# A change to a kernel

A Trainium2 kernel in raw Bass. Each change is traced through the code before it is run; then its result is given, and at the end why.

## The inputs

From the reference program:

~~~python
kernel_name = 'mk_conv_preact_d2_conv_nchw32_r4_d6d470'
~~~

The reference program's inputs, by name, type and shape:

~~~text
x: float32 [8, 32, 64, 64]
L0_conv_W_ih_f: float32 [64, 32]
L0_conv_W_hh_f: float32 [64, 16]
L0_conv_b_ih_f: float32 [64]
L0_conv_b_hh_f: float32 [64]
L0_conv_W_ih_b: float32 [64, 32]
L0_conv_W_hh_b: float32 [64, 16]
L0_conv_b_ih_b: float32 [64]
L0_conv_b_hh_b: float32 [64]
L0_conv_W_lin: float32 [32, 32]
L0_conv_b_lin: float32 [32]
L1_conv_conv_w: float32 [32, 32, 3, 3]
L1_conv_conv_b: float32 [32]
L1_conv_offx_dw_w: float32 [32, 1, 3, 3]
L1_conv_offx_dw_b: float32 [32]
L1_conv_offx_bn_g: float32 [32]
L1_conv_offx_bn_b: float32 [32]
L1_conv_offx_pw_w: float32 [9, 32, 1, 1]
L1_conv_offx_pw_b: float32 [9]
L1_conv_offy_dw_w: float32 [32, 1, 3, 3]
L1_conv_offy_dw_b: float32 [32]
L1_conv_offy_bn_g: float32 [32]
L1_conv_offy_bn_b: float32 [32]
L1_conv_offy_pw_w: float32 [9, 32, 1, 1]
L1_conv_offy_pw_b: float32 [9]
L1_conv_dscx_w: float32 [32, 32, 9]
L1_conv_dscy_w: float32 [32, 32, 9]
L1_conv_fus_w: float32 [32, 96, 1, 1]
L1_conv_fus_bn_g: float32 [32]
L1_conv_fus_bn_b: float32 [32]
~~~

## The kernel

This version passes the check below. Parts that the changes do not touch are left out, as marked.

~~~python
import concourse.bass as bass
from concourse import mybir
from contextlib import ExitStack
F32 = mybir.dt.float32
BF16 = mybir.dt.bfloat16
P = 128
Q = 4
C = 32
S = 64
PIX = S * S
L = 2 * PIX
HID = 16
K = 9
SEQ = 2 * S
ROWS = 8
CH = ROWS * S
NCH = L // CH
PAD = S + 2
PARTS = 3
# ... lines 20 to 34 stand in the diff
    ds = bass.ds
    ctx = ExitStack()
    with ctx:
        def sb(name, shape, dt=F32):
            return ctx.enter_context(nc.sbuf_tensor(name, shape, dt))
        def sem(name):
            return ctx.enter_context(nc.semaphore(name))
        xs = sb("xs", [P, L])
        img = sb("img", [P, 2 * PAD * PAD])
        seq = sb("seq", [P, (S + 1) * SEQ])
        wide = sb("wide", [P, 2 * L])
        offs = sb("offs", [P, 2 * L], BF16)
        wc = sb("wc", [P, 2, K * C])
        vecs = sb("vecs", [P, NVEC])
# ... lines 49 to 60 stand in the diff
        acc = seq[:, 0:L]
        accv = acc.rearrange("p (b h w) -> p b h w", b=2, h=S)
        o = 0
        def region(n):
            nonlocal o
            o += n
            return wide[:, o - n:o]
        wx_s = region(2 * 4 * P).rearrange("p (d g m) -> p d g m", d=2, g=4)
        whh_s = region(4 * P).rearrange("p (g m) -> p g m", g=4)
        wlin_s = region(2 * P).rearrange("p (d m) -> p d m", d=2)
        gb_f = region(2 * P)[0:12, :].rearrange("p (a m) -> p a m", a=2)
        gb_r = region(P)[0:12, :]
        gb_1 = region(P // 2)[0:12, :].bitcast(BF16)
        gb_2 = region(P // 2)[0:12, :].bitcast(BF16)
        gb_b = region(P // 2)[0:12, :].bitcast(BF16)
        gi_b = region(CH // 2)[0:12, :].bitcast(BF16)
        gc = region(2 * P)
        sif = region(2 * P)
        prod = region(2 * P)
        so = region(P)
        tc_ = region(P)
        dsc_s = region(2 * K * P)[0:C, :].rearrange("p (a k m) -> p a k m", a=2, k=K)
        f23_s = region(3 * C)[0:C, :].rearrange("p (a m) -> p a m", a=3)
        assert o <= 2 * L
        h_x = wide[:, 0:L]
        h_y = wide[:, L:2 * L]
        hxv = h_x.rearrange("p (b h w) -> p b h w", b=2, h=S)
# ... lines 88 to 98 stand in the diff
        of = offs[:, :].bitcast(F32)
# ... lines 100 to 108 stand in the diff
        xg_ready = sem("xg_ready"); gb_ready = sem("gb_ready")
        gif_ready = sem("gif_ready"); o_ready = sem("o_ready"); sif_ready = sem("sif_ready")
        prod_ready = sem("prod_ready"); c_ready = sem("c_ready"); tc_ready = sem("tc_ready")
        h_ready = sem("h_ready"); lin_ready = sem("lin_ready"); x1_ready = sem("x1_ready")
        fuse_mm = sem("fuse_mm"); zeroed = sem("zeroed"); fuse_ev = sem("fuse_ev"); pool_chain = sem("pool_chain")
# ... lines 114 to 136 stand in the diff
            for q in range(Q):
                for b in range(2):
                    sp.dma_start(xv[C * q:C * q + C, b], x[2 * q + b]).then_inc(x_in, 16)
# ... lines 140 to 148 stand in the diff
                for q in range(Q):
                    sp.dma_start(out[2 * q + b, :, h0:h0 + 16, :],
                                 fin.rearrange("p (b h w) -> p b h w", b=2, h=S)[C * q:C * q + C, b, h0:h0 + 16]
                                 ).then_inc(stored, 16)
            sp.wait_ge(stored, 16 * 8 * Q)
        @block.gpsimd
        def _(pool):
            chain = [0]
            def step(ins):
# ... lines 158 to 180 stand in the diff
                    s_ = slice(C * q, C * q + C)
                    w3 = wc[s_, a, :].rearrange("p (k o) -> p k o", k=K)
                    nc.gpsimd.tensor_copy(wm[s_, a, q, 0:P].rearrange("p (k o) -> p k o", k=4), w3[:, 0:8:2, :])
                    nc.gpsimd.tensor_copy(wm[s_, a, q, P:2 * P].rearrange("p (k o) -> p k o", k=4), w3[:, 1:8:2, :])
# ... lines 185 to 214 stand in the diff
            act.wait_ge(fuse_mm, 3)
# ... lines 216 to 222 stand in the diff
            norm_sqrt(GN1, 2)
            def gates(s, par, wait):
                act.wait_ge(gif_ready, wait)
                nc.scalar.activation(sif, ps[2 * par][:, P:3 * P], ACT.Sigmoid)
                nc.scalar.activation(gc[:, 0:P], ps[2 * par][:, 0:P], ACT.Tanh).then_inc(sif_ready, 1)
                act.wait_ge(o_ready, wait)
                nc.scalar.activation(so, ps[2 * par + 1][:, 0:P], ACT.Sigmoid)
                act.wait_ge(c_ready, wait)
                nc.scalar.activation(tc_, gc[:, P:2 * P], ACT.Tanh).then_inc(tc_ready, 1)
            with act.Fori(0, S // 2) as it:
                for par in range(2):
                    gates(None, par, it * 2 + (par + 1))
            norm_sqrt(GN2, 2)
            nc.scalar.nop().then_inc(conv_ev, 2)
            with act.Fori(0, NCH // 2) as it:
                for par in range(2):
# ... lines 239 to 244 stand in the diff
                for n in range(4):
# ... lines 246 to 268 stand in the diff
                v = ds(c * (L // 8), L // 8)
                nc.scalar.activation(fin[:, v], acc[:, v], ACT.Relu, bias=coef[:, BNF, 1, 0:1],
                                     scale=coef[:, BNF, 0, 0:1]).then_inc(fin_relu, 1)
        @block.vector
        def _(dve):
            chain = [0]
            def step(ins):
                chain[0] += 1
                ins.then_inc(link, 1)
                dve.wait_ge(link, chain[0])
            def norm(i, n, eps, gamma, beta):
                v = nc.vector
                m, var = mv[:, 0:n, 0], mv[:, 0:n, 1]
                t = [nt[:, j, 0:n] for j in range(8)]
                sc, sh = coef[:, i, 0, 0:n], coef[:, i, 1, 0:n]
                gm, gv = ps[NORM_BANK][:, 0:n], ps[NORM_BANK][:, 8:8 + n]
# ... lines 285 to 288 left out
                step(v.tensor_tensor(t[1], t[1], t[1], ALU.mult))
                v.tensor_tensor(t[1], t[1], var, ALU.add).then_inc(dev_in, 1)
                dve.wait_ge(var_out, i + 1)
                v.tensor_scalar(t[2], gv, float(eps), None, ALU.add).then_inc(sqrt_in, 1)
# ... lines 293 to 307 left out
            def stats_of(src, b):
                for r in range(NCH // 2):
                    n = b * (NCH // 2) + r
                    last = nc.vector.bn_stats(stats[:, n, :], src(b, r))
                return last
            def aggregate(n):
                for j in range(n):
                    k = NCH // n
                    last = nc.vector.bn_aggr(mv[:, j, :], stats[:, j * k:(j + 1) * k, :])
                step(last)
            flat = lambda t: (lambda b, r: t[:, b * PIX + r * CH:b * PIX + (r + 1) * CH])
            dve.wait_ge(x_in, 16 * 2 * Q)
# ... lines 320 to 324 left out
            for b in range(2):
                nc.vector.tensor_scalar(xg[:, b], xv[:, b], coef[:, GN1, 0, b:b + 1], coef[:, GN1, 1, b:b + 1],
                                        ALU.mult, ALU.add).then_inc(xg_ready, 1)
            dve.wait_ge(lstm_in, 16 * 5)
# ... lines 329 to 332 left out
            nc.vector.scalar_tensor_tensor(gb_b, gb_2, vecs[0:12, V_G2:V_G2 + 1], gb_r,
                                           ALU.mult, ALU.add).then_inc(gb_ready, 1)
            dve.wait_ge(zeroed, 1)
            nc.vector.nop().then_inc(h_ready, 1)
            with dve.Fori(0, S) as s_:
                dve.wait_ge(sif_ready, s_ + 1)
                nc.vector.tensor_tensor(prod, sif, gc, ALU.mult).then_inc(prod_ready, 1)
                dve.wait_ge(prod_ready, s_ + 1)
                nc.vector.tensor_tensor(gc[:, P:2 * P], prod[:, 0:P], prod[:, P:2 * P], ALU.add).then_inc(c_ready, 1)
                dve.wait_ge(tc_ready, s_ + 1)
                nc.vector.tensor_tensor(seq[:, ds((s_ + 1) * SEQ, SEQ)], so, tc_, ALU.mult).then_inc(h_ready, 1)
            nc.vector.nop().then_inc(x1_ready, 4)
            with dve.Fori(0, NCH // 2) as it:
                for par in range(2):
                    dve.wait_ge(lin_ready, it * 2 + (par + 1))
                    for b in range(2):
                        xr = xv[:, b, ds(it * 8 + 4 * par, 4), :]
                        nc.vector.scalar_tensor_tensor(
                            xr, ps[4 + par][:, :].rearrange("p (f b t) -> p b f t", f=4, b=2)[:, b],
                            vecs[:, V_BLIN:V_BLIN + 1], xr, ALU.add, ALU.add).then_inc(x1_ready, 1)
            dve.wait_ge(x1_ready, 4 + 2 * NCH)
# ... lines 354 to 358 left out
            for b in range(2):
                nc.vector.tensor_scalar(pad[:, b, 1:1 + S, 1:1 + S], xv[:, b], coef[:, GN2, 0, b:b + 1],
                                        coef[:, GN2, 1, b:b + 1], ALU.mult, ALU.add).then_inc(pad_ready, 1)
            dve.wait_ge(pad_ready, 2)
            for a in range(2):
                for t in range(9):
                    for b in range(2):
                        src = pad_rows(b, 0, t // 3, t % 3, S)
                        w = vecs[:, V_DW + 9 * a + t:V_DW + 9 * a + t + 1]
                        if t == 0:
                            ins = nc.vector.tensor_scalar(hv[a][:, b], src, w, vecs[:, V_DWB + a:V_DWB + a + 1],
                                                          ALU.mult, ALU.add)
                        else:
                            dve.wait_ge(dw_done, 18 * a + 2 * t + b - 1)
                            ins = nc.vector.scalar_tensor_tensor(hv[a][:, b], src, w, hv[a][:, b], ALU.mult, ALU.add)
                        ins.then_inc(dw_done, 1)
                dve.wait_ge(dw_done, 18 * (a + 1))
                h = (h_x, h_y)[a]
                stats_of(flat(h), 0)
# ... lines 378 to 430 stand in the diff
                    def chunk(r, rprev, ahead):
                        hats(r, g0, 0)
                        if ahead:
                            gather(a, b, rprev, 1, r * 2 + 2 * g0)
# ... lines 435 to 443 stand in the diff
            gather(1, 1, 7, 1, 2 * 2 * NCH)
            dve.wait_ge(out_read, 2 + 2 * 2 * NCH)
            stats_of(flat(acc), 0)
            step(stats_of(flat(acc), 1))
            aggregate(1)
            norm(BNF, 1, BN_EPS, vecs[:, V_FG:V_FG + 1], vecs[:, V_FB:V_FB + 1])
            for c in range(8):
                v = ds(c * (L // 8), L // 8)
                dve.wait_ge(fin_relu, c + 1)
                nc.vector.tensor_tensor(fin[:, v], fin[:, v], xs[:, v], ALU.add).then_inc(fin_ready, 1)
        @block.tensor
        def _(pe):
            mm = nc.tensor.matmul
            def norm_mm(i, n):
                m = avgs[:, 0 if i <= GN2 else 1, :]
                pe.wait_ge(mean_in, i + 1)
                mm(ps[NORM_BANK][:, 0:n], m, nt[:, 0, 0:n], start=True, stop=True).then_inc(mean_out, 1)
                pe.wait_ge(dev_in, i + 1)
                mm(ps[NORM_BANK][:, 8:8 + n], m, nt[:, 1, 0:n], start=True, stop=True).then_inc(var_out, 1)
            pe.wait_ge(conv_in, 16 * 6)
            for a in range(2):
                for k in range(K):
                    last = mm(ps[a][:, k * C:(k + 1) * C], dsc_s[:, a, k, :], f23_s[:, a, :], start=(k == 0), stop=(k == K - 1))
                last.then_inc(fuse_mm, 1)
            for t in range(9):
                last = mm(ps[2 + t // 4][:, (t % 4) * P:(t % 4 + 1) * P], cw_s[:, t, :], fus_s, start=(t % 4 == 0), stop=(t % 4 == 3 or t == 8))
            pe.wait_ge(misc_in, 32)
            mm(ps[5][:, 0:1], fus_s, vecs[:, V_CONVB:V_CONVB + 1], start=True, stop=True).then_inc(fuse_mm, 1)
# ... lines 472 to 479 left out
            def gates_h(col, par, count):
                pe.wait_ge(h_ready, count)
                for g in range(4):
                    last = mm(ps[2 * par + g // 3][:, (g % 3) * P:(g % 3 + 1) * P], whh_s[:, g, :], seq[:, col],
                              start=False, stop=(g >= 2))
                    if g == 2:
                        last.then_inc(gif_ready, 1)
                last.then_inc(o_ready, 1)
            pe.wait_ge(lstm_in, 16 * 5)
            pe.wait_ge(gb_ready, 1)
            pe.wait_ge(xg_ready, 2)
            pe.wait_ge(fuse_ev, 3)
            gates_x(0, S - 1, 0)
            with pe.Fori(0, S // 2 - 1) as it:
                for par in range(2):
                    gates_h(ds(it * (2 * SEQ) + par * SEQ, SEQ), par, it * 2 + (par + 1))
                    gates_x(ds(it * 2 + (par + 1), 1), ds(it * -2 + (S - 2 - par), 1), 1 - par)
            gates_h(ds((S - 2) * SEQ, SEQ), 0, S - 1)
            gates_x(S - 1, 0, 1)
            gates_h(ds((S - 1) * SEQ, SEQ), 1, S)
            pe.wait_ge(h_ready, S + 1)
            with pe.Fori(0, NCH // 2) as it:
                for par in range(2):
                    pe.wait_ge(x1_ready, it * 4 + (2 * par + 2))
                    mm(ps[4 + par][:, :], wlin_s[:, 0, :], seq[:, ds(it * (8 * SEQ) + (4 * par + 1) * SEQ, 4 * SEQ)],
                       start=True, stop=False)
                    for i in range(4):
                        last = mm(ps[4 + par][:, i * SEQ:(i + 1) * SEQ], wlin_s[:, 1, :],
                                  seq[:, ds(it * (-8 * SEQ) + (S - 4 * par - i) * SEQ, SEQ)], start=False, stop=(i == 3))
# ... lines 509 to 617 stand in the diff
    wx = np.zeros((P, 2, 4, P), f)
    whh = np.zeros((P, 4, P), f)
    wlin = np.zeros((P, 2, P), f)
    gb = np.zeros((12, 2, P), f)
    for q in range(Q):
        for d, n in enumerate("fb"):
            col = slice(q * 32 + d * HID, q * 32 + (d + 1) * HID)
            wih, wh = g[f"L0_conv_W_ih_{n}"], g[f"L0_conv_W_hh_{n}"]
            for j, t in enumerate(order):
                wx[q * 32:(q + 1) * 32, d, j, col] = wih[t * HID:(t + 1) * HID].T
                whh[col, j, col] = wh[t * HID:(t + 1) * HID].T
                for p in range(PARTS):
                    gb[4 * p + j, 0, col] = g[f"L0_conv_b_ih_{n}"][t * HID:(t + 1) * HID]
                    gb[4 * p + j, 1, col] = g[f"L0_conv_b_hh_{n}"][t * HID:(t + 1) * HID]
            wlin[col, d, q * 32:(q + 1) * 32] = g["L0_conv_W_lin"][:, d * HID:(d + 1) * HID].T
    gi = np.zeros((12, CH), f)
    for p in range(PARTS):
        for j in range(4):
            gi[4 * p + j, j * P:(j + 1) * P] = 1
    cw = np.zeros((P, K, P), f)
    fus = np.zeros((P, P), f)
    fw = g["L1_conv_fus_w"][:, :, 0, 0]
    for q in range(Q):
        s = slice(q * 32, (q + 1) * 32)
        for t in range(9):
            cw[s, t, s] = g["L1_conv_conv_w"][:, :, t // 3, t % 3]
        fus[s, s] = fw[:, 0:32].T
    f23 = np.zeros((C, 3, C), f)
    f23[:, 0] = fw[:, 32:64].T
    f23[:, 1] = fw[:, 64:96].T
    dsc = np.zeros((C, 2, K, P), f)
    pw = np.zeros((P, 2, NROW), f)
    vec = np.zeros((P, NVEC), f)
    for a, n in enumerate("xy"):
        w = g[f"L1_conv_dsc{n}_w"]
        pww, pwb = g[f"L1_conv_off{n}_pw_w"][:, :, 0, 0], g[f"L1_conv_off{n}_pw_b"]
        for q in range(Q):
            s = slice(q * 32, (q + 1) * 32)
            for k in range(K):
                dsc[:, a, k, s] = w[:, :, k]
            for p in range(PARTS):
                r = p * NOFF + q * K
                pw[s, a, r:r + K] = pww.T
                vec[r:r + K, V_PWB + a] = pwb
            vec[s, V_DWB + a] = g[f"L1_conv_off{n}_dw_b"]
            vec[s, V_BNG + a] = g[f"L1_conv_off{n}_bn_g"]
            vec[s, V_BNB + a] = g[f"L1_conv_off{n}_bn_b"]
            vec[s, V_DW + 9 * a:V_DW + 9 * a + 9] = g[f"L1_conv_off{n}_dw_w"].reshape(C, 9)
        vec[ONE_ROW, V_PWB + a] = 1
    for q in range(Q):
        s = slice(q * 32, (q + 1) * 32)
        vec[s, V_BLIN] = g["L0_conv_b_lin"]
# ... lines 670 to 677 stand in the diff
    avg = np.zeros((P, 2, P), f)
    avg[:, 0] = 0.5 * (ch[:, None] // 2 == ch[None] // 2)
    avg[:, 1] = 0.25 * (ch[:, None] % C == ch[None] % C)
    sel = np.zeros((NROW, NSEL, P), f)
    for n in range(NSEL):
        for e in range(2):
            q, k = (n // 4, 2 * (n % 4) + e) if n < 4 * Q else (2 * (n - 4 * Q) + e, 8)
            for p in range(PARTS):
# ... lines 686 to 695 stand in the diff
    from concourse import mybir as _mybir
    from concourse.bass_utils import run_bass_kernel_spmd as _run
    nc = _bacc.Bacc("TRN2", target_bir_lowering=False, num_devices=1)
    arrays, args = {}, {}
    for name, a in layout(inputs).items():
        a = _np.ascontiguousarray(a)
        arrays[f"in_{name}_dram"] = a
        args[name] = nc.dram_tensor(f"in_{name}_dram", a.shape, _mybir.dt.from_np(a.dtype), kind="ExternalInput").ap()
    args["fus"] = (args["fus"], args.pop("f23"))
    out = nc.dram_tensor("out_0_dram", (2 * Q, C, S, S), _mybir.dt.float32, kind="ExternalOutput").ap()
    build(nc, out=out, **args)
    r = _run(nc, [arrays], core_ids=[0])
    return r.results[0]["out_0_dram"]
~~~

## The check

Each version is built for the chip and then run in the instruction-level simulator with its race detector on. The run must end, and the outputs must be finite and agree with the reference within bounds. A version can fail by a data race, a semaphore race, a deadlock, NaN or inf, wrong values, a read of memory that it has not written, or a refusal by the build. The simulator fills memory that was never written with NaN and refuses most reads of bytes that still belong to an earlier tile.

## Change 1, to the kernel above

~~~diff
--- before.py
+++ after.py
@@ -20,15 +20,17 @@
 NOFF = Q * K
 ONE_ROW = PARTS * NOFF
 NROW = ONE_ROW + 2
+HROWS = ROWS // 2
+SL = HROWS * S
 NSEL = Q * 4 + 2
 GN_EPS = 1e-5
 BN_EPS = 1e-5
 GN1, GN2, BNX, BNY, BNF = range(5)
-(V_BLIN, V_CONVB, V_FG, V_FB, V_M1, V_M2, V_G1, V_G2) = range(8)
-V_DWB, V_BNG, V_BNB, V_PWB = 8, 10, 12, 14
-V_DW = 16
+(V_BLIN, V_CONVB, V_FG, V_FB, V_G1, V_G2) = range(6)
+V_DWB, V_BNG, V_BNB, V_PWB = 6, 8, 10, 12
+V_DW = 14
 NVEC = V_DW + 18
-def build(nc, x, wx, whh, wlin, gate_bias, gate_ind, cw, fus, dsc, pw, vec, avg, sel, pos, out):
+def build(nc, x, wx, whh, wlin, gate_bias, gate_ind, cw, fus, dsc, pw, dm, vec, avg, sel, pos, out):
     ACT = mybir.ActivationFunctionType
     ALU = mybir.AluOpType
     AX = mybir.AxisListType
@@ -49,12 +51,15 @@
         avgs = sb("avgs", [P, 2, P])
         sels = sb("sels", [NROW, NSEL, P], BF16)
         pws = sb("pws", [P, 2, NROW])
+        y8 = sb("y8", [P, 2, Q, HROWS, C])
         stats = sb("stats", [P, NCH, 6])
-        mv = sb("mv", [P, 2, 2])
-        nt = sb("nt", [P, 8, 2])
-        coef = sb("coef", [P, 5, 2, 2])
-        cbias = sb("cbias", [P, 1])
-        ps = [ctx.enter_context(nc.psum_tensor(f"ps{i}", [P, CH], F32)) for i in range(8)]
+        small = sb("small", [P, 41])
+        mv = small[:, 0:4].rearrange("p (n a) -> p n a", a=2)
+        nt = small[:, 4:20].rearrange("p (a n) -> p a n", n=2)
+        coef = small[:, 20:40].rearrange("p (i a n) -> p i a n", a=2, n=2)
+        cbias = small[:, 40:41]
+        psum = ctx.enter_context(nc.psum_tensor("psum", [P, 8 * CH], F32))
+        ps = [psum[:, i * CH:(i + 1) * CH] for i in range(8)]
         xv = xs[:, :].rearrange("p (b f t) -> p b f t", b=2, f=S)
         xg = img[:, 0:L].rearrange("p (b f t) -> p b f t", b=2, f=S)
         pad = img[:, :].rearrange("p (b h w) -> p b h w", b=2, h=PAD)
@@ -88,11 +93,10 @@
         hyv = h_y.rearrange("p (b h w) -> p b h w", b=2, h=S)
         hv = (hxv, hyv)
         o = 0
-        vt = region(2 * 4 * CH).rearrange("p (a k n) -> p a k n", a=2, k=4)
-        v8 = region(2 * CH).rearrange("p (a n) -> p a n", a=2)
-        yt = region(2 * ROWS * P).rearrange("p (a r m) -> p a r m", a=2, r=ROWS)
-        y8 = region(4 * ROWS * C).rearrange("p (a r m) -> p a r m", a=4, r=ROWS)
-        xc = region(2 * CH).rearrange("p (a n) -> p a n", a=2)
+        vt = region(2 * 4 * Q * SL).rearrange("p (a k q n) -> p a k q n", a=2, k=4, q=Q)
+        v8 = region(2 * 2 * SL).rearrange("p (a q n) -> p a q n", a=2, q=2)
+        yt = region(2 * Q * HROWS * P).rearrange("p (a q r m) -> p a q r m", a=2, q=Q, r=HROWS)
+        xc = region(2 * SL).rearrange("p (a n) -> p a n", a=2)
         wm = region(2 * Q * K * C).rearrange("p (a q n) -> p a q n", a=2, q=Q)
         assert o <= 2 * L
         fin = h_y
@@ -100,9 +104,10 @@
         cw_s = of[:, 0:K * P].rearrange("p (k m) -> p k m", k=K)
         cwf = of[:, K * P:2 * K * P].rearrange("p (k m) -> p k m", k=K)
         fus_s = of[:, 2 * K * P:2 * K * P + P]
+        dmask = seq[0:ONE_ROW + 1, L:L + NROW].bitcast(BF16).rearrange("p (a n) -> p a n", a=2)
         ob = [offs[:, a * L:(a + 1) * L] for a in range(2)]
         x_in = sem("x_in"); lstm_in = sem("lstm_in"); conv_in = sem("conv_in"); misc_in = sem("misc_in")
-        pos_in = sem("pos_in"); stored = sem("stored")
+        pos_in = sem("pos_in"); dmask_in = sem("dmask_in"); act_turn = sem("act_turn"); stored = sem("stored")
         mean_in = sem("mean_in"); mean_out = sem("mean_out"); dev_in = sem("dev_in")
         var_out = sem("var_out"); sqrt_in = sem("sqrt_in"); sqrt_out = sem("sqrt_out")
         norm_done = sem("norm_done"); link = sem("link")
@@ -114,23 +119,22 @@
         pad_zero = sem("pad_zero"); pad_ready = sem("pad_ready");
         conv_mm = sem("conv_mm"); conv_ev = sem("conv_ev")
         dw_done = sem("dw_done"); relu_done = sem("relu_done")
-        off_mm = sem("off_mm"); off_ev = sem("off_ev"); part1 = sem("part1"); rest1 = sem("rest1")
-        part2 = sem("part2"); part3 = sem("part3"); rows_set = sem("rows_set")
+        off_mm = sem("off_mm"); part1 = sem("part1"); rest1 = sem("rest1")
+        part2 = sem("part2"); rest2 = sem("rest2"); part3 = sem("part3"); rows_set = sem("rows_set")
         wm_zero = sem("wm_zero"); wm_ready = sem("wm_ready"); y8_zero = sem("y8_zero")
         xc_ready = sem("xc_ready"); d_ready = sem("d_ready"); d_read = sem("d_read"); v_ready = sem("v_ready")
         y_ready = sem("y_ready"); y_read = sem("y_read"); y8_ready = sem("y8_ready"); y8_read = sem("y8_read")
         out_ready = sem("out_ready"); out_read = sem("out_read"); fin_relu = sem("fin_relu"); fin_ready = sem("fin_ready")
         def pad_rows(b, row, dy, dx, n):
             return pad[:, b, ds(row + dy, n), dx:dx + S]
-        def slot_hats(q):
-            return 5 if q % 2 == 0 else 4
-        HATS = sum(slot_hats(q) for q in range(Q))
-        HATS_BEFORE = [0, 5, 9, 14]
-        def hat_tile(q, i):
-            return vt[:, q % 2, i, :] if i < 4 else v8[:, q // 2, :]
+        HATS = 9
+        def hat_tile(par, i):
+            return v8[:, par, :, :] if i == 8 else vt[:, par, i // 2, 2 * (i % 2):2 * (i % 2) + 2, :]
+        HAT_STEP = (0, 1, 3, 4, 6, 7, 9, 10, 12)
+        D_BANK, Y_BANK, Y8_BANK, O_BANK = (0, 1, 2), (3, 4), 5, (6, 7)
         ND = 3
-        D_BANK, Y_BANK, Y8_BANK, O_BANK = (0, 1, 2), (3, 4), 5, (6, 7)
         NORM_BANK = 7
+        CONV_SPLIT = 2
         block = ctx.enter_context(nc.Block())
         @block.sync
         def _(sp):
@@ -140,9 +144,11 @@
             sp.dma_start(wx_s, wx).then_inc(lstm_in, 16)
             sp.dma_start(whh_s, whh).then_inc(lstm_in, 16)
             sp.dma_start(wlin_s, wlin).then_inc(lstm_in, 16)
+            sp.wait_ge(lin_ready, NCH)
+            sp.dma_start(dmask, dm.bitcast(BF16)).then_inc(dmask_in, 16)
             sp.wait_ge(conv_ev, 2 + NCH)
             for a in range(2):
-                sp.dma_start(ob[a][ONE_ROW + 1:ONE_ROW + 2, :], pos).then_inc(pos_in, 16)
+                sp.dma_start(ob[a][ONE_ROW + 1:ONE_ROW + 2, :], pos.bitcast(BF16)).then_inc(pos_in, 16)
             for c in range(8):
                 sp.wait_ge(fin_ready, c + 1)
                 b, h0 = c // 4, 16 * (c % 4)
@@ -158,23 +164,13 @@
                 chain[0] += 1
                 ins.then_inc(pool_chain, 1)
                 pool.wait_ge(pool_chain, chain[0])
+            nc.gpsimd.memset(y8[:, :, :, :, :], 0.0).then_inc(y8_zero, 1)
             nc.gpsimd.memset(gc, 0.0)
             nc.gpsimd.memset(seq[:, 0:SEQ], 0.0).then_inc(zeroed, 1)
             pool.wait_ge(o_ready, S)
             nc.gpsimd.memset(pad[:, :, 0:PAD:PAD - 1, :], 0.0).then_inc(pad_zero, 1)
             nc.gpsimd.memset(pad[:, :, 1:1 + S, 0:PAD:PAD - 1], 0.0).then_inc(pad_zero, 1)
-            pool.wait_ge(conv_ev, 2 + NCH)
-            def part(a, c, ready, count, done):
-                pool.wait_ge(ready, count)
-                nc.gpsimd.tensor_copy(ob[a][0:ONE_ROW + 1, c], h_x[0:ONE_ROW + 1, c]).then_inc(done, 1)
-            for a in range(2):
-                part(a, ds(0, CH), off_ev, a * NCH + 3, part1)
-                with pool.Fori(1, NCH) as c:
-                    part(a, ds(c * CH, CH), off_ev, c + (a * NCH + 3), part1)
-                    part(a, ds((c - 1) * CH, CH), rest1, c + a * NCH, part2)
-                part(a, ds(L - CH, CH), rest1, (a + 1) * NCH, part2)
-            pool.wait_ge(part3, 2 * NCH)
-            nc.gpsimd.memset(y8, 0.0).then_inc(y8_zero, 1)
+            pool.wait_ge(part3, 2 + NCH)
             step(nc.gpsimd.memset(wm, 0.0))
             for a in range(2):
                 for q in range(Q):
@@ -185,30 +181,32 @@
                     last = nc.gpsimd.tensor_copy(wm[s_, a, q, 2 * P:2 * P + C], w3[:, 8, :])
             last.then_inc(wm_ready, 1)
             pool.wait_ge(wm_ready, 1)
-            def chunk_src(a, c):
-                b, r = c // 8, c % 8
-                if a == 0:
-                    return pad[:, b, 1 + ROWS * r:1 + ROWS * r + ROWS, 1:1 + S]
-                return pad[:, b, 1:1 + S, 1 + ROWS * r:1 + ROWS * r + ROWS].rearrange("p h w -> p w h")
-            for a in range(2):
-                for c in range(NCH):
-                    g = a * NCH + c
-                    if g >= 2:
-                        pool.wait_ge(y_ready, 2 * Q * (g - 1))
-                    nc.gpsimd.tensor_copy(xc[:, g % 2, :].rearrange("p (r n) -> p r n", r=ROWS),
-                                          chunk_src(a, c)).then_inc(xc_ready, 1)
+            def chunk(a, b, r, g, fresh):
+                for par in range(2):
+                    if not fresh:
+                        pool.wait_ge(y8_ready, r * 2 + (2 * g + par - 1))
+                    r4 = ds(r * ROWS + (1 + HROWS * par), HROWS)
+                    src = pad[:, b, r4, 1:1 + S] if a == 0 else pad[:, b, 1:1 + S, r4].rearrange("p h w -> p w h")
+                    nc.gpsimd.tensor_copy(xc[:, par, :].rearrange("p (r n) -> p r n", r=HROWS), src).then_inc(xc_ready, 1)
+            for a in range(2):
+                for b in range(2):
+                    g0 = a * NCH + b * 8
+                    if g0 == 0:
+                        chunk(a, b, 0, 0, True)
+                    with pool.Fori(1 if g0 == 0 else 0, 8) as r:
+                        chunk(a, b, r, g0, False)
         @block.scalar
         def _(act):
             act.dma_start(vecs[:, :], vec).then_inc(misc_in, 16)
             act.dma_start(avgs[:, :, :], avg).then_inc(misc_in, 16)
             act.dma_start(gb_f, gate_bias).then_inc(lstm_in, 16)
-            act.dma_start(gi_b, gate_ind).then_inc(lstm_in, 16)
+            act.dma_start(gi_b, gate_ind.bitcast(BF16)).then_inc(lstm_in, 16)
             act.dma_start(dsc_s, dsc).then_inc(conv_in, 16)
             act.dma_start(f23_s[:, 0:3, :], fus[1]).then_inc(conv_in, 16)
             act.dma_start(cw_s, cw).then_inc(conv_in, 16)
             act.dma_start(fus_s, fus[0]).then_inc(conv_in, 16)
             act.dma_start(pws[:, :, :], pw).then_inc(conv_in, 16)
-            act.dma_start(sels[:, :, :], sel).then_inc(conv_in, 16)
+            act.dma_start(sels[:, :, :], sel.bitcast(BF16)).then_inc(conv_in, 16)
             for a in range(2):
                 act.wait_ge(fuse_mm, a + 1)
                 nc.scalar.activation(wc[:, a, :], ps[a][:, 0:K * C], ACT.Copy, scale=-1.0).then_inc(fuse_ev, 1)
@@ -216,7 +214,7 @@
             for n in range(3):
                 m = min(4, K - 4 * n) * P
                 last = nc.scalar.activation(of[:, K * P + 4 * P * n:K * P + 4 * P * n + m], ps[2 + n][:, 0:m], ACT.Copy)
-            nc.scalar.activation(cbias[:, :], ps[5][:, 0:1], ACT.Copy).then_inc(fuse_ev, 1)
+            nc.scalar.activation(cbias, ps[5][:, 0:1], ACT.Copy).then_inc(fuse_ev, 1)
             def norm_sqrt(i, n):
                 act.wait_ge(sqrt_in, i + 1)
                 nc.scalar.activation(nt[:, 3, 0:n], nt[:, 2, 0:n], ACT.Sqrt).then_inc(sqrt_out, 1)
@@ -239,6 +237,7 @@
                     act.wait_ge(conv_mm, it * 2 + (par + 1))
                     nc.scalar.activation(acc[:, ds(it * (2 * CH) + par * CH, CH)], ps[par][:, :], ACT.Identity,
                                          bias=cbias[:, 0:1]).then_inc(conv_ev, 1)
+            nc.scalar.nop().then_inc(part3, 2)
             for a in range(2):
                 norm_sqrt(BNX + a, 1)
                 act.wait_ge(norm_done, BNX + a + 1)
@@ -246,23 +245,20 @@
                     v = wide[:, a * L + n * (L // 4):a * L + (n + 1) * (L // 4)]
                     nc.scalar.activation(v, v, ACT.Relu, bias=coef[:, BNX + a, 1, 0:1],
                                          scale=coef[:, BNX + a, 0, 0:1]).then_inc(relu_done, 1)
-            nc.scalar.nop().then_inc(off_ev, 2)
-            for a in range(2):
-                with act.Fori(0, NCH // 2) as it:
-                    for par in range(2):
-                        act.wait_ge(off_mm, it * 2 + (a * NCH + par + 1))
-                        if a == 1:
-                            act.wait_ge(part3, it * 2 + (par + 1))
-                        nc.scalar.activation(h_x[0:ONE_ROW + 1, ds(it * (2 * CH) + par * CH, CH)],
-                                             ps[par][0:ONE_ROW + 1, :], ACT.Identity,
-                                             bias=vecs[0:ONE_ROW + 1, V_PWB + a:V_PWB + a + 1]).then_inc(off_ev, 1)
-            act.wait_ge(part3, 2 * NCH)
+                with act.Fori(0, NCH // 4) as it:
+                    for ready, done in ((off_mm, part1), (rest1, part2), (rest2, part3)):
+                        for par in range(2):
+                            act.wait_ge(ready, it * 2 + (a * NCH // 2 + par + 1))
+                            act.sem_inc(act_turn, 1)
+                            nc.scalar.activation(ob[a][0:ONE_ROW + 1, ds(it * (4 * CH) + par * 2 * CH, 2 * CH)],
+                                                 psum[0:ONE_ROW + 1, par * 2 * CH:(par + 1) * 2 * CH], ACT.Identity,
+                                                 bias=vecs[0:ONE_ROW + 1, V_PWB + a:V_PWB + a + 1]).then_inc(done, 1)
             with act.Fori(0, 2 * NCH) as g:
-                for q in range(Q):
-                    for i in range(slot_hats(q)):
-                        n = HATS_BEFORE[q] + i
-                        act.wait_ge(d_ready, g * HATS + (n + 1))
-                        nc.scalar.activation(hat_tile(q, i), ps[D_BANK[n % ND]][:, :], ACT.Abs).then_inc(d_read, 1)
+                for par in range(2):
+                    for i in range(HATS):
+                        act.wait_ge(d_ready, g * (2 * HATS) + (par * HATS + i + 1))
+                        nc.scalar.activation(hat_tile(par, i), ps[D_BANK[i % ND]].rearrange("p (q n) -> p q n", q=2),
+                                             ACT.Abs).then_inc(d_read, 1)
             norm_sqrt(BNF, 1)
             act.wait_ge(norm_done, BNF + 1)
             for c in range(8):
@@ -378,53 +374,33 @@
                 step(stats_of(flat(h), 1))
                 aggregate(1)
                 norm(BNX + a, 1, BN_EPS, vecs[:, V_BNG + a:V_BNG + a + 1], vecs[:, V_BNB + a:V_BNB + a + 1])
-            def rest(a, c, count):
-                v = h_x[0:ONE_ROW + 1, c]
-                dve.wait_ge(part1, count)
-                nc.vector.scalar_tensor_tensor(v, ob[a][0:ONE_ROW + 1, c], vecs[0:ONE_ROW + 1, V_M1:V_M1 + 1], v,
-                                               ALU.mult, ALU.add).then_inc(rest1, 1)
-            def last_part(a, c, count):
-                dve.wait_ge(part2, count)
-                v = ob[a][0:ONE_ROW + 1, c]
-                nc.vector.scalar_tensor_tensor(v, v, vecs[0:ONE_ROW + 1, V_M2:V_M2 + 1], h_x[0:ONE_ROW + 1, c],
-                                               ALU.mult, ALU.add).then_inc(part3, 1)
-            for a in range(2):
-                rest(a, ds(0, CH), a * NCH + 1)
-                with dve.Fori(1, NCH) as c:
-                    rest(a, ds(c * CH, CH), c + (a * NCH + 1))
-                    last_part(a, ds((c - 1) * CH, CH), c + a * NCH)
-                last_part(a, ds(L - CH, CH), (a + 1) * NCH)
             nc.vector.nop().then_inc(out_read, 2)
-            dve.wait_ge(part3, 2 * NCH)
             dve.wait_ge(y8_zero, 1)
-            def hats(g, gn, q):
-                for i in range(slot_hats(q)):
-                    v = hat_tile(q, i)
-                    dve.wait_ge(d_read, g * HATS + (gn * HATS + HATS_BEFORE[q] + i + 1))
+            def hats(r, g, par):
+                for i in range(HATS):
+                    v = hat_tile(par, i)
+                    dve.wait_ge(d_read, r * (2 * HATS) + (g * 2 * HATS + par * HATS + i + 1))
                     nc.vector.tensor_scalar(v, v, 1.0, 1.0, ALU.min, ALU.subtract).then_inc(v_ready, 1)
-                    if i == 3:
-                        evac_y(g, gn, q, 0)
-                evac_y(g, gn, q, 1)
-                if q % 2 == 0:
-                    dve.wait_ge(y8_ready, g * 2 + (2 * gn + q // 2 + 1))
-                    for e in range(2):
-                        last = nc.vector.tensor_copy(
-                            y8[S * e:S * e + S, q + e, :, :],
-                            ps[Y8_BANK][S * e:S * e + S, 0:ROWS * C].rearrange("p (r m) -> p r m", r=ROWS))
-                    last.then_inc(y8_read, 1)
-            def evac_y(g, gn, q, half):
-                dve.wait_ge(y_ready, g * (2 * Q) + (gn * 2 * Q + 2 * q + half + 1))
-                nc.vector.tensor_copy(yt[:, q % 2, 4 * half:4 * half + 4, :],
-                                      ps[Y_BANK[half]][:, :].rearrange("p (r m) -> p r m", r=4)).then_inc(y_read, 1)
-            def gather(a, b, r, half, count):
-                s_ = slice(2 * C * half, 2 * C * half + 2 * C)
-                if a == 0:
-                    v = accv[s_, b, ds(ROWS * r, ROWS), :]
-                else:
-                    v = accv[s_, b, :, ds(ROWS * r, ROWS)].rearrange("p h w -> p w h")
+                    if i % 2 == 1 and i > 1:
+                        evac_y(r, g, par, i // 2 - 1)
+                evac_y(r, g, par, 3)
+                dve.wait_ge(y8_ready, r * 2 + (2 * g + par + 1))
+                for e in range(2):
+                    last = nc.vector.tensor_copy(
+                        y8[S * e:S * e + S, par, e:Q:2, :, :],
+                        ps[Y8_BANK][S * e:S * e + S, 0:2 * HROWS * C].rearrange("p (q r m) -> p q r m", q=2, r=HROWS))
+                last.then_inc(y8_read, 1)
+            def evac_y(r, g, par, q):
+                dve.wait_ge(y_ready, r * (2 * Q) + (g * 2 * Q + par * Q + q + 1))
+                nc.vector.tensor_copy(yt[:, par, q, :, :], ps[Y_BANK[q % 2]].rearrange("p (r m) -> p r m", r=HROWS)
+                                      ).then_inc(y_read, 1)
+            def gather(a, b, r, par, count):
+                r4 = ds(r * ROWS + HROWS * par, HROWS)
+                v = accv[:, b, r4, :] if a == 0 else accv[:, b, :, r4].rearrange("p h w -> p w h")
                 dve.wait_ge(out_ready, count)
-                nc.vector.tensor_tensor(v, ps[O_BANK[half]][s_, :].rearrange("p (r n) -> p r n", r=ROWS), v,
+                nc.vector.tensor_tensor(v, ps[O_BANK[par]][:, 0:SL].rearrange("p (r n) -> p r n", r=HROWS), v,
                                         ALU.add).then_inc(out_read, 1)
+            dve.wait_ge(part3, 2 + NCH)
             for a in range(2):
                 for b in range(2):
                     g0 = a * NCH + b * 8
@@ -435,9 +411,7 @@
                         elif g0:
                             gather((g0 // 8 - 1) // 2, (g0 // 8 - 1) % 2, 7, 1, 2 * g0)
                         hats(r, g0, 1)
-                        hats(r, g0, 2)
                         gather(a, b, r, 0, r * 2 + (2 * g0 + 1))
-                        hats(r, g0, 3)
                     chunk(0, None, False)
                     with dve.Fori(1, 8) as r:
                         chunk(r, r - 1, True)
@@ -509,109 +483,109 @@
                     last.then_inc(lin_ready, 1)
             norm_mm(GN2, 2)
             pe.wait_ge(pad_ready, 2)
-            for b in range(2):
-                with pe.Fori(0, 4) as it:
+            def conv(b, lo, hi):
+                with pe.Fori(lo, hi) as it:
                     for par in range(2):
                         pe.wait_ge(conv_ev, it * 2 + (8 * b + par + 1))
                         for t in range(9):
-                            last = mm(ps[par][:, :], cwf[:, t, :], pad_rows(b, it * (2 * ROWS) + ROWS * par, t // 3, t % 3, ROWS),
+                            last = mm(ps[par], cwf[:, t, :], pad_rows(b, it * (2 * ROWS) + ROWS * par, t // 3, t % 3, ROWS),
                                       start=(t == 0), stop=(t == 8))
                         last.then_inc(conv_mm, 1)
+            conv(0, 0, 4)
+            conv(1, 0, CONV_SPLIT)
             norm_mm(BNX, 1)
-            norm_mm(BNY, 1)
+            conv(1, CONV_SPLIT, 4)
             pe.wait_ge(conv_ev, 2 + NCH)
-            for a in range(2):
+            pe.wait_ge(dmask_in, 16)
+            for a in range(2):
+                if a == 1:
+                    norm_mm(BNY, 1)
                 pe.wait_ge(relu_done, 4 * (a + 1))
                 for b in range(2):
-                    with pe.Fori(0, 4) as it:
-                        for par in range(2):
-                            pe.wait_ge(off_ev, it * 2 + (a * NCH + 8 * b + par + 1))
-                            r0 = ds(it * (2 * ROWS) + ROWS * par, ROWS)
+                    with pe.Fori(0, 2) as it:
+                        for n in range(4):
+                            if n % 2 == 0:
+                                pe.wait_ge(part3, it * 2 + (a * NCH // 2 + 4 * b + n // 2 + 1))
+                            r0 = ds(it * (4 * ROWS) + ROWS * n, ROWS)
                             rhs = hv[a][:, b, r0, :] if a == 0 else hv[a][:, b, :, r0].rearrange("p h w -> p w h")
-                            mm(ps[par][0:NROW, :], pws[:, a, :], rhs, start=True, stop=True).then_inc(off_mm, 1)
-            def dist(a, c_off, q, i, wait):
-                n = HATS_BEFORE[q] + i
-                k = 4 * q + i if i < 4 else 4 * Q + q // 2
-                if wait is not None:
-                    pe.wait_ge(d_read, wait)
-                mm(ps[D_BANK[n % ND]][:, :], sels[:, k, :], offs[0:NROW, c_off], start=True, stop=True
-                   ).then_inc(d_ready, 1)
-            def project(a, par, q, r):
+                            last = mm(ps[n][0:NROW, :], pws[:, a, :], rhs, start=True, stop=True)
+                            if n % 2 == 1:
+                                last.then_inc(off_mm, 1)
+                        for m, (ready, done) in enumerate(((part1, rest1), (part2, rest2))):
+                            for n in range(4):
+                                if n % 2 == 0:
+                                    pe.wait_ge(ready, it * 2 + (a * NCH // 2 + 4 * b + n // 2 + 1))
+                                last = mm(ps[n][0:NROW, :], dmask[:, m, :],
+                                          ob[a][0:ONE_ROW + 1, ds(it * (4 * CH) + (8 * b + n) * CH, CH)],
+                                          start=False, stop=True, skip_group_check=True)
+                                if n % 2 == 1:
+                                    last.then_inc(done, 1)
+            def dist(s, slots, par, off, i):
+                if not (isinstance(s, int) and (s + slots) * HATS + i < ND):
+                    pe.wait_ge(d_read, s * HATS + (slots * HATS + i - ND + 1))
+                for e in range(2):
+                    k = 4 * Q + e if i == 8 else 4 * (2 * (i % 2) + e) + i // 2
+                    last = mm(ps[D_BANK[i % ND]][:, e * SL:(e + 1) * SL], sels[:, k, :], offs[0:NROW, off],
+                              start=(e == 0), stop=(e == 1))
+                last.then_inc(d_ready, 1)
+            def project(a, s, slots, par, q, r):
                 x_r = xc[:, par, r * S:(r + 1) * S]
-                bank, rr = ps[Y_BANK[r // 4]], r % 4
+                if r == 0 and not (isinstance(s, int) and (s + slots) * Q + q < 2):
+                    pe.wait_ge(y_read, s * Q + (slots * Q + q - 1))
                 for e in range(2):
-                    last = mm(bank[S * e:S * e + S, rr * P:(rr + 1) * P], x_r, wm[:, a, q, e * P:(e + 1) * P],
-                              start=(rr == 0), stop=(rr == 3))
-                if rr == 3:
+                    last = mm(ps[Y_BANK[q % 2]][S * e:S * e + S, r * P:(r + 1) * P], x_r, wm[:, a, q, e * P:(e + 1) * P],
+                              start=(r == 0), stop=(r == HROWS - 1))
+                if r == HROWS - 1:
                     last.then_inc(y_ready, 1)
-                if q % 2 == 0:
-                    for e in range(2):
-                        last = mm(ps[Y8_BANK][S * e:S * e + S, r * C:(r + 1) * C], x_r, wm[:, a, q + e, 2 * P:2 * P + C],
-                                  start=(r == 0), stop=(r == ROWS - 1))
-                    if r == ROWS - 1:
-                        last.then_inc(y8_ready, 1)
-            def prepare_begin(q, g, gn):
-                if q == 0:
-                    pe.wait_ge(xc_ready, g + (gn + 1))
-            def slot(a, par, q, cur, nxt):
-                for r in range(ROWS):
-                    if nxt is not None:
-                        na, npar, nq, ng, ngn, off = nxt
-                        if r == 0:
-                            prepare_begin(nq, ng, ngn)
-                        if r < slot_hats(nq):
-                            n = HATS_BEFORE[nq] + r + HATS * ngn
-                            w = None if (isinstance(ng, int) and ng * HATS + n < ND) else ng * HATS + (n - ND + 1)
-                            dist(na, off, nq, r, w)
-                        if r % 4 == 0:
-                            u = 2 * (Q * ngn + nq) + r // 4
-                            if not (isinstance(ng, int) and ng * 2 * Q + u < 2):
-                                pe.wait_ge(y_read, ng * (2 * Q) + (u - 1))
-                        if r == 0 and nq % 2 == 0:
-                            m = 2 * ngn + nq // 2
-                            if not (isinstance(ng, int) and ng * 2 + m < 1):
-                                pe.wait_ge(y8_read, ng * 2 + m)
-                        project(na, npar, nq, r)
-                    if cur is not None:
-                        q, g, gn = cur
-                        if r == 0:
-                            pe.wait_ge(v_ready, g * HATS + (HATS * gn + HATS_BEFORE[q] + slot_hats(q)))
-                            pe.wait_ge(y_read, g * (2 * Q) + (2 * (Q * gn + q) + 2))
-                            pe.wait_ge(y8_read, g * 2 + (2 * gn + q // 2 + 1))
-                            if q % 2 == 0:
-                                pe.wait_ge(out_read, g * 2 + (2 * gn + q // 2 + 1))
-                        o_ap = ps[O_BANK[q // 2]][C * q:C * q + C, r * S:(r + 1) * S]
-                        for k in range(4):
-                            mm(o_ap, yt[:, q % 2, r, k * C:(k + 1) * C], vt[:, q % 2, k, r * S:(r + 1) * S],
-                               start=(r == 0 and k == 0), stop=False)
-                        last = mm(o_ap, y8[:, q, r, :], v8[:, q // 2, r * S:(r + 1) * S], start=False, stop=(r == ROWS - 1))
-                        if r == ROWS - 1 and q % 2 == 1:
-                            last.then_inc(out_ready, 1)
+                if q == 0 and r == 0 and not (isinstance(s, int) and s + slots < 1):
+                    pe.wait_ge(y8_read, s + slots)
+                e, n = q % 2, (q // 2) * HROWS + r
+                last = mm(ps[Y8_BANK][S * e:S * e + S, n * C:(n + 1) * C], x_r, wm[:, a, q, 2 * P:2 * P + C],
+                          start=(n == 0), stop=(n == 2 * HROWS - 1))
+                if q == Q - 1 and r == HROWS - 1:
+                    last.then_inc(y8_ready, 1)
+            GROUPS = HROWS * 5
+            STEPS = Q * HROWS
+            def product(par, group):
+                r, k = group // 5, group % 5
+                cols = slice(r * S, (r + 1) * S)
+                for q in range(Q):
+                    w, v = ((y8[:, par, q, r, :], v8[:, par, q // 2, cols]) if k == 4 else
+                            (yt[:, par, q, r, k * C:(k + 1) * C], vt[:, par, k, q, cols]))
+                    last = mm(ps[O_BANK[par]][C * q:C * q + C, cols], w, v, start=(group == 0), stop=(group == GROUPS - 1))
+                if group == GROUPS - 1:
+                    last.then_inc(out_ready, 1)
+            def slot(a, s, slots, par, off):
+                if slots is not None:
+                    pe.wait_ge(v_ready, s * HATS + (slots + 1) * HATS)
+                    pe.wait_ge(y_read, s * Q + (slots + 1) * Q)
+                    pe.wait_ge(y8_read, s + (slots + 1))
+                    pe.wait_ge(out_read, s + (slots + 1))
+                for i in range(STEPS):
+                    if off is not None:
+                        nslots = 0 if slots is None else slots + 1
+                        if i == 0:
+                            pe.wait_ge(xc_ready, s + (nslots + 1))
+                        if i in HAT_STEP:
+                            dist(s, nslots, 1 - par, off, HAT_STEP.index(i))
+                        project(a, s, nslots, 1 - par, i // HROWS, i % HROWS)
+                    if slots is not None:
+                        for group in range(i * GROUPS // STEPS, (i + 1) * GROUPS // STEPS):
+                            product(par, group)
             pe.wait_ge(pos_in, 32)
-            pe.wait_ge(part3, 2 * NCH)
+            pe.wait_ge(part3, 2 + NCH)
             pe.wait_ge(wm_ready, 1)
             for a in range(2):
-                base = a * NCH
-                off0 = a * L
-                slot(a, 0, 0, None, (a, 0, 0, 0, base, ds(off0, CH)))
-                def pair(g, c_of, last_pair):
+                s0 = 2 * a * NCH
+                slot(a, s0, None, 1, ds(a * L, SL))
+                with pe.Fori(0, NCH - 1) as g:
                     for par in range(2):
-                        gn = base + par
-                        for q in range(Q):
-                            if q < Q - 1:
-                                nxt = (a, par, q + 1, g, gn, c_of(par))
-                            elif last_pair and par == 1:
-                                nxt = None
-                            else:
-                                nxt = (a, 1 - par, 0, g, gn + 1, c_of(par + 1))
-                            slot(a, par, q, (q, g, gn), nxt)
-                with pe.Fori(0, NCH // 2 - 1) as it:
-                    pair(it * 2, lambda k: ds(it * (2 * CH) + (off0 + k * CH), CH), False)
-                pair(NCH - 2, lambda k: ds(off0 + (NCH - 2 + k) * CH, CH), True)
+                        slot(a, g * 2, s0 + par, par, ds(g * CH + (a * L + (par + 1) * SL), SL))
+                slot(a, 2 * NCH - 2, s0, 0, ds(a * L + L - SL, SL))
+                slot(a, 2 * NCH - 2, s0 + 1, 1, None)
             norm_mm(BNF, 1)
 def layout(inputs):
     import numpy as np
-    import ml_dtypes
     f = np.float32
     g = {k: np.asarray(v) for k, v in inputs.items()}
     order = (2, 0, 1, 3)
@@ -670,8 +644,6 @@
         vec[s, V_CONVB] = g["L1_conv_conv_b"]
         vec[s, V_FG] = g["L1_conv_fus_bn_g"]
         vec[s, V_FB] = g["L1_conv_fus_bn_b"]
-    vec[NOFF:ONE_ROW, V_M1] = -1
-    vec[2 * NOFF:ONE_ROW, V_M2] = -1
     vec[4:12, V_G1] = -1
     vec[8:12, V_G2] = -1
     ch = np.arange(P)
@@ -686,10 +658,14 @@
                 sel[p * NOFF + q * K + k, n, e * S:(e + 1) * S] = 1
             sel[ONE_ROW, n, e * S:(e + 1) * S] = -np.arange(S)
             sel[ONE_ROW + 1, n, e * S:(e + 1) * S] = 1
+    dm = np.zeros((ONE_ROW + 1, 2, NROW), f)
+    for m in range(2):
+        rows = np.arange((m + 1) * NOFF, ONE_ROW)
+        dm[rows, m, rows] = -1
     pos = np.tile(np.arange(S), L // S)[None].astype(f)
-    bf = ml_dtypes.bfloat16
-    return dict(x=g["x"], wx=wx, whh=whh, wlin=wlin, gate_bias=gb, gate_ind=gi.astype(bf), cw=cw, fus=fus, f23=f23,
-                dsc=dsc, pw=pw, vec=vec, avg=avg, sel=sel.astype(bf), pos=pos.astype(bf))
+    bits = lambda a: (a.view(np.uint32) >> 16).astype(np.uint16)
+    return dict(x=g["x"], wx=wx, whh=whh, wlin=wlin, gate_bias=gb, gate_ind=bits(gi), cw=cw, fus=fus, f23=f23,
+                dsc=dsc, pw=pw, dm=bits(dm), vec=vec, avg=avg, sel=bits(sel), pos=bits(pos))
 def kernel(**inputs):
     import numpy as _np
     import concourse.bacc as _bacc
~~~

### Trace

1. The hunks in diff order:
   - Constants: HROWS=4, SL=256; the V_ indices are renumbered and NVEC becomes 32.
   - Allocations: a separate `y8`; mv, nt, coef and cbias become views of `small`; one `psum` tensor is sliced into eight banks.
   - `wide` is re-cut. `dmask` sits in `seq` columns 8192 to 8301.
   - Semaphores: dmask_in, act_turn and rest2 added; off_ev dropped.
   - SP loads `dmask`, and the bf16 inputs travel as uint16 bits.
   - Pool loses the offset copies, and its xc loop becomes half-chunks.
   - ACT splits the offsets into three bf16 parts from PSUM. PE subtracts with `dmask`.
   - DVE hats, evacuations and gathers, and the PE slots, are re-counted for 64 half-chunk slots.

2. Space, in bytes per partition: xs 32768, img 34848, seq 33280, wide 65536, offs 32768, wc 2304, vecs 128, avgs 1024, sels 4608, pws 880, y8 4096, stats 384, small 164. The sum is 212788. The Trainium skill's SBUF page gives about 208 KiB usable, which this sum nearly fills. Rounding each tensor up to 64 bytes adds 32+16+28=76. In `wide`: 8192+1024+4096+512+2304=16128, at most 16384.

3. Is `dmask` free when it is written? Its 110 fp32 columns end at 8302 of 8320, and bitcast to 220 bf16, which is 2×110. The region is the last `seq` row, read by the linear matmuls. `sp.wait_ge(lin_ready, NCH)` wants all 16 chunk increments, and `acc` stops at 8192. PE takes `pe.wait_ge(dmask_in, 16)` before use. Writer and readers are ordered.

4. Are the uint16 bits right? `a.view(np.uint32) >> 16` truncates fp32. The values are 0, ±1 and integers up to 63, all exact in bf16. The renumbered V_ ranges do not overlap: 0–5, 6–7, 8–9, 10–11, 12–13, 14–31.

5. Does splitting the convolution around `norm_mm(BNX, 1)` deadlock? PE waits on mean_in and dev_in there, which DVE raises after its depthwise work on `pad`; no printed DVE line there needs ACT. ACT's sqrt stands after all 16 convolution evacuations, and PE resumes `conv(1, 2, 4)` after var_out. At it=2, par=0 the wait is 4+8+1=13: 2 nops plus 11 evacuations, so chunk 10 is out of the bank before chunk 12 writes. It drains. Norm bank 7 is apart from banks 0 and 1.

6. Offset arithmetic: does omitting the bias from PSUM break the residual? PSUM holds p. ACT writes bf16(p+b) to ob. The matmul with -1 on rows 36–107 leaves p-bf16(p+b), and ACT adds b again, giving the remainder. The second mask, rows 72–107, removes that remainder's bf16. Row 108 becomes 0+1. The `start=False` matmuls hit the same 110 rows and columns as the `start=True` one, so the written bits are set and they add.

7. Offset counts. Per axis off_mm, part1, rest1, part2, rest2 and part3 each get 8. First trip: PE part3 waits are 1 and 2, met by `nop().then_inc(part3, 2)`. At it=1 the waits are 3 and 4, after ACT's first two third-parts. For a=1, b=1, it=1, n=2 the wait is 2+8+4+1+1=16. The final total is 18=2+NCH. ACT reads banks 0–1 or 2–3 whole, and PE re-enters a pair only after that pair's part1, part2 or part3. ob is overwritten only after rest1 or rest2, raised by the PE matmuls that read it. The `of` weights beneath ob[0] are finished: PE and the pos load wait for conv_ev 18. `act_turn` has no waiter.

8. Could ACT's wait for BNY leave PE stuck? PE completes axis 0 first, then `norm_mm(BNY, 1)`. ACT is past axis 0 and waits sqrt_in. DVE reaches that norm independently. No cycle.

9. Does pool overwrite `xc` early? Slot s=2g+par reuses the buffer of s-2. The wait `r * 2 + (2 * g + par - 1)` is s-1 y8_ready increments. That increment sits on the last projection matmul of a slot, and the tensor-engine page says matmuls complete in program order. Slot 2 waits 1; slot 63 waits 62. The first `wm` and `xc` writes follow part3 18, when all reads of hv are over. `y8` is memset by pool, and DVE waits y8_zero.

10. Distances. Nine hats per slot is a multiple of ND=3, so bank i%3 agrees across slots. The wait is n-2 reads for global index n, which covers n-3. Slot 0 skips its first three; slot 1, i=0 waits 7. Selector 4q+k for hats 0–7 and 16+e for hat 8 match the layout. In one bank, e=0 starts and e=1 writes columns whose bits were just cleared, so it overwrites.

11. Projections. Bank q%2 waits u-1 evacuations for u=4s+q: slot 1, q=0 waits 3. Y8 columns n=0–7 take 256 fp32, and the two partition halves each have their own start. Deadlock check inside a slot: q=2 at step 8 needs evacuation 0, after hat 3, issued at step 4. q=3 at step 12 needs evacuation 1, after hat 5, issued at step 7. Both are earlier.

12. Products. Twenty groups over 16 steps run 0 to 19, starting per 32-partition quadrant. The slot waits on 9(s+1) hats, 4(s+1) Y copies, s+1 Y8 copies and out_read s+1; slot 2 waits 3, the gather of slot 0 above two nops. Buffers of parity 1-par are rewritten only after this slot's distances and projections, which follow the previous slot's products on PE.

13. Loop ends. Fifteen trips make slots 0–29, then 30 and 31; the last offset is L-SL. For a=1 the prologue is slot 32: xc_ready 33, with pool waiting y8_ready 31. DVE gathers slot 31 at count 32 after `hats(…, 0)` and before `hats(…, 1)`. The final gather waits 64, then out_read 66. All match.

14. New operands: ACT reads two PSUM banks at once, which the advanced-details page allows. Pool touches no PSUM, and `tensor_tensor` takes one PSUM input. `fin` overlays `wide` after all gathers.

15. No fault stands. The riskiest new access is the in-place rewrite of ob and its PSUM pair between ACT and PE, closed by the part1/rest1/part2/rest2/part3 waits. The tight SBUF total is the next risk. The forecast is a pass.

Verdict before the run: it passes the check (chance of passing: 83 in 100).

### Result

The version passed the check.

## Why change 1 passed

A near version failed with a data race:

~~~text
RaceCondition: Single-core race (core 0)
WRITE(wide) without proper synchronization with prior op READ(wide) which is PE instruction #1318, but this WRITE is only synchronized with PE instructions through #1317.
Prior Instruction I-2989 :  PE Matmult out=[dt.float32@psum_set+264928:[[4096, 64], [1, 32]]] in=[dt.float32@wide_set+14944:[[16384, 128], [1, 32]], dt.float32@wide_set+13504:[[16384, 128], [1, 64]]] start_tensor_calc=False stop_tensor_calc=True tile_size=(128, 64) tile_position=(0, 64)  update:S[y8_ready]++1
[cut]
~~~

From that version to this one:

~~~diff
--- before.py
+++ after.py
@@ -185,5 +185,5 @@
                 for par in range(2):
                     if not fresh:
-                        pool.wait_ge(y_ready, r * (2 * Q) + Q * (2 * g + par - 1))
+                        pool.wait_ge(y8_ready, r * 2 + (2 * g + par - 1))
                     r4 = ds(r * ROWS + (1 + HROWS * par), HROWS)
                     src = pad[:, b, r4, 1:1 + S] if a == 0 else pad[:, b, 1:1 + S, r4].rearrange("p h w -> p w h")
~~~

The easiest place to break was Pool's rewrite of `xc`. Each half-chunk slot reuses the buffer of the slot two before it, and PE reads that buffer in `project`. In `project` each step issues the `ps[Y_BANK[q % 2]]` pair first and one `ps[Y8_BANK]` matmul after it. At q=3, r=3 the `y_ready` increment therefore precedes one more matmul that reads `x_r`. That matmul carries `last.then_inc(y8_ready, 1)`.

The near version waited on `y_ready`. Its message says the write is synchronized with PE "only" through #1317, while the prior read is #1318, a matmul with "update:S[y8_ready]++1". Its [1, 32] output and `tile_position=(0, 64)` fit the Y8 matmul with e=1. The writer is not printed; it is likely the `tensor_copy` into `xc`.

The passing line, `pool.wait_ge(y8_ready, r * 2 + (2 * g + par - 1))`, waits for the final reader of slot s-2: slot 2 waits for 1, slot 63 for 62. The rule comes from the code and the message: the wait must cover the buffer's last reader. The tensor-engine page adds that matmuls complete in program order, so that increment covers the earlier reads too.

The trace in hindsight. Step 9 decided it: it puts the `y8_ready` increment "on the last projection matmul of a slot", which is what the near version's wait lacked.

Steps 5 and 12 are loose in "2 nops" and "two nops": in each case it is one nop whose `then_inc` adds 2. The waits they give are right.

The other recounted numbers hold, among them the 212788-byte sum, the wait of 13 in step 5 and slot 1's waits of 7 and 3. Step 5 speaks only of printed DVE lines, some being left out. The pass settles the doubts over space, the split convolution and the residual matmuls in the simulator; the chip was not run.

To carry over. When a buffer's reuse is guarded by a count from its readers, check that the increment covers the last instruction that reads it (on PE it may sit on that matmul or on a later one), especially where one step issues two kinds of matmul on the same operand with separate semaphores.
